# A change to a kernel

A Trainium2 kernel in raw Bass. Each change is traced through the code before it is run; then its result is given, and at the end why.

## The kernel

This version passes the check below. Parts that the changes do not touch are left out, as marked.

~~~python
from contextlib import ExitStack
import concourse.bass as bass
import numpy as np
from concourse import mybir
ALU = mybir.AluOpType
ACT = mybir.ActivationFunctionType
F32 = mybir.dt.float32
BF16 = mybir.dt.bfloat16
AX_X = mybir.AxisListType.X
ds = bass.ds
B, CH, IMG, PATCH = 16, 3, 96, 16
SIDE = IMG // PATCH
S = SIDE * SIDE
T = B * S
PD = PATCH * PATCH * CH
D = 192
P = 128
TP = 96
NT = T // TP
KP, KC = 96, D // 96
HB = B // 2
TH = HB * S
PK = PD // P
DI = 2 * D
DC = DI // P
NS = 16
CONV = 4
E = 8
NH, DH = 12, 16
GI = 3
GT = GI * S
NG = -(-B // GI)
HG = 4
HA = NH // HG
EPS = 1e-5
BIG = float(2.0 ** 100)
LIMIT = 10.0
SILU_LIMIT = LIMIT / (1.0 + float(np.exp(-LIMIT)))
EXP_SAFE = 30.0
QUAD = 4
WORK, DECAY = 5, 3
SLOTS = P
CHUNK = 256
ROW = 512
EXP_MAX = T // SLOTS + 1
SPLIT_EARLY = 5
SPLIT_MID = 7
SPLIT_FIRST = 3
RANK_AT = 64
NQ = NS // QUAD
UNITS = DC * 2 * NQ
TAB = "natural_log_exp_and_others"
class Layer:
    def __init__(self, hid, top, shared):
        self.hid, self.top, self.shared = hid, top, shared
        self.chunks = hid // CHUNK
        self.first = -(-T // SLOTS) if shared else 0
        self.routed = (top * T + E * (SLOTS - 1)) // SLOTS
        self.tiles = self.first + self.routed
        self.experts = E + shared
        self.a, self.b, self.d = 2 * hid, hid, hid // P * D
        self.cols = self.a + self.b + self.d
LAYERS = (Layer(512, 1, 0), Layer(768, 2, 1))
def group_tokens(g):
    return min(GT, T - g * GT)
def build(nc, a, out):
    with ExitStack() as ctx:
        def sb(name, shape, dt=F32):
            return ctx.enter_context(nc.sbuf_tensor(name, shape, dt))
        sems = {}
        def sem(name):
            if name not in sems:
                sems[name] = ctx.enter_context(nc.semaphore(name))
            return sems[name]
        class Chain:
            def __init__(self, eng, name):
                self.eng, self.s, self.n = eng, sem(name), 0
            def __call__(self, ins, lag=0):
                self.n += 1
                ins.then_inc(self.s, 1)
                if self.n > lag:
                    self.eng.wait_ge(self.s, self.n - lag)
        ps = ctx.enter_context(nc.psum_tensor("ps", [P, 8, 512], F32))
# ... lines 84 to 92 left out
        L0, L1 = LAYERS
        X0, Y0 = 0, (L1.experts - 1) * L1.cols
        big = sb("big", [P, Y0 + L0.experts * L0.cols])
# ... lines 96 to 101 left out
        def carve(cols, rows=P):
            nonlocal o
            o += cols
            return big[0:rows, o - cols:o]
        U = QUAD * TH
# ... lines 107 to 142 left out
        at = o
# ... lines 144 to 148 left out
        at = o
# ... lines 150 to 162 left out
        kbd_at = Y0 - HA * HG * T
        kbd = big[:, kbd_at:Y0].rearrange("p (a j t) -> p a j t", a=HA, j=HG)
        class Tiles:
            def __init__(self, at):
                nonlocal o
                o = at
                self.row = carve(NT * ROW // 2, TP).bitcast(BF16).rearrange("p (n c) -> p n c", n=NT)
                self.xt = carve(2 * ROW // 2).bitcast(BF16).rearrange("p (r c) -> p r c", r=2)
                self.xT = carve(2 * ROW // 2).bitcast(BF16).rearrange("p (r k m) -> p r k m", r=2, k=4)
                self.gs = carve(2 * CHUNK).rearrange("p (r c) -> p r c", r=2)
                self.up = carve(2 * CHUNK).rearrange("p (r c) -> p r c", r=2)
                self.hf = carve(2 * CHUNK).rearrange("p (r c) -> p r c", r=2)
                self.hb = carve(2 * CHUNK).bitcast(BF16).rearrange("p (r w c) -> p r w c", r=2, w=2)
                self.hT = carve(2 * CHUNK).bitcast(BF16).rearrange("p (r k m) -> p r k m", r=2, k=4)
                self.ot = carve(2 * D).rearrange("p (r d) -> p r d", r=2)
                self.back = [big[0:TP, at + NT * D * k:at + NT * D * (k + 1)].rearrange("p (n d) -> p n d", n=NT)
                             for k in range(3)]
        tiles_cols = NT * ROW // 2 + 4 * ROW // 2 + 10 * CHUNK + 2 * D
        tl = (Tiles(Y0 - tiles_cols), Tiles(Y0 + L1.cols))
        early = min(Y0 - tiles_cols, kbd_at) // L1.cols
        wr = sb("wr", [KP, 2, KC, E])
        rb = sb("rb", [TP, 2, E])
        cst = sb("cst", [TP, 8 + EXP_MAX + E * E + L1.tiles])
        first = cst[:, 0:8]
        steps = cst[:, 8:8 + EXP_MAX]
        before = cst[:, 8 + EXP_MAX:8 + EXP_MAX + E * E].rearrange("p (e f) -> p e f", e=E)
        numbers = cst[:, 8 + EXP_MAX + E * E:]
        tri = sb("tri", [TP, 2, TP], BF16)
        identb = sb("identb", [P, P], BF16)
        rt = sb("rt", [TP, 11, NT, E])
        zrow = rt[:].rearrange("p r n e -> p (r n e)")[:, 0:ROW // 2].bitcast(BF16)
        rs = sb("rs", [TP, 4, NT])
        rk = sb("rk", [TP, 2, NT])
        slotf = sb("slotf", [TP, NT])
        te_pairs = sb("te_pairs", [TP, 24])
        slot = sb("slot", [TP, 2, 2, NT], mybir.dt.uint32)
# ... lines 199 to 201 left out
        tei = sb("tei", [TP, 2, 2, 24], mybir.dt.int32)
        mp = sb("mp", [TP, NT])
        block = ctx.enter_context(nc.Block())
        xs_d = [nc.dram_tensor(f"sorted{n}", (LAYERS[n].tiles * SLOTS, ROW), BF16, kind="Internal").ap() for n in range(2)]
        od_d = [nc.dram_tensor(f"made{n}", (LAYERS[n].tiles * SLOTS, D), F32, kind="Internal").ap() for n in range(2)]
        per_half = DC * NQ
        c_units = list(range(NQ)) + list(range(per_half - 1, per_half - 1 + NQ))
        def half(ap, n):
            return ap[:, n * TH:(n + 1) * TH]
        def ge(eng, s, value):
            if not isinstance(value, int) or value > 0:
                eng.wait_ge(s, value)
        def all_stored(eng, L):
            for par in range(2):
                eng.wait_ge(sem(f"od{L}_{par}"), 16 * ((LAYERS[L].tiles + 1 - par) // 2))
        def sweep(eng, L, step, peel):
            lay = LAYERS[L]
            for n in range(lay.first + peel):
                step(n, n % 2)
            start = lay.first + peel
            rounds = (lay.tiles - start - 3) // 2
            with eng.Fori(0, rounds) as i:
                for t in range(2):
                    step(2 * i + (start + t), (start + t) % 2)
            for n in range(start + 2 * rounds, lay.tiles):
                step(n, n % 2)
        @block.sync
        def _(sp):
            def load(dst, name, key=None):
                sp.dma_start(dst, a[name]).then_inc(sem("ld_" + (key or name)), 16)
            load(wp, "wp")
            load(gin[:], "gin")
            for n in range(2):
                sp.dma_start(xT[:, :, n * TH:(n + 1) * TH], a["xT"][:, :, n * TH:(n + 1) * TH]).then_inc(
                    sem(f"ld_xT{n}"), 16)
            load(win, "win")
            load(wconv[:], "wconv", "small")
            load(bconv[:], "bconv", "small")
            load(bdt[:], "bdt", "small")
            load(negA[:], "alog", "small")
            load(dskip[:], "dskip", "small")
            load(wbc, "wbc", "proj")
            load(wdt, "wdt", "proj")
            load(sel, "sel", "proj")
            load(wout, "wout", "proj")
            landed = [0, 0]
            pieces = 0
            def load_expert(L, e):
                nonlocal pieces
                lay = LAYERS[L]
                src = a[f"ex{L}"][e]
                dst = wf32[L][:, e, :]
                sp.dma_start(dst[:, 0:lay.a], src[:, 0:lay.a]).then_inc(sem(f"ld_ex{pieces // 2 % 2}"), 16)
                for n in range(2):
                    ge(sp, sem("land_used"), pieces - 1)
                    sp.dma_start(land[:, n, 0:lay.b], src[:, lay.a + n * lay.b:lay.a + (n + 1) * lay.b]).then_inc(
                        sem(f"ld_land{n}"), 16)
                    pieces += 1
                sp.dma_start(dst[:, lay.a + lay.b:], src[:, 2 * lay.a:]).then_inc(sem(f"ld_ex{(pieces // 2 - 1) % 2}"), 16)
            for e in range(3):
                load_expert(0, e)
            load(wr[:], "wr")
            load(rb[:], "rb", "wr")
            load(cst[:], "cst", "wr")
            load(tri[:], "tri", "wr")
            load(identb[:], "identb", "wr")
            sp.wait_ge(sem("zrow"), 1)
            for L in range(2):
                n = LAYERS[L].tiles * SLOTS // TP
                sp.dma_start(xs_d[L].rearrange("(n p) c -> p n c", p=TP),
                             zrow.unsqueeze(1).to_broadcast([TP, n, ROW])).then_inc(sem(f"cleared{L}"), 16)
            for e in range(3, E):
                load_expert(0, e)
            sp.wait_ge(sem("mo_mm"), NT)
            for e in range(early):
                load_expert(1, e)
            sp.wait_ge(sem("s_mm"), NG * HA)
            for e in range(early, L1.experts):
                load_expert(1, e)
            for i in range(NT):
                sp.wait_ge(sem("h_final"), i + 1)
                sp.dma_start(out[i * TP:(i + 1) * TP, :], h[:, i, :]).then_inc(sem("stored"), 16)
            sp.wait_ge(sem("stored"), 16 * NT)
        @block.tensor
        def _(pe):
            def mm(o_, l, r, start, stop):
                return nc.tensor.matmul(o_, l, r, start=start, stop=stop)
# ... lines 289 to 334 left out
            def spread(bank, row, hf):
                return mm(ps[:, bank, 0:TH], sel[:, row, :], half(bcp, hf), True, True)
# ... lines 337 to 344 left out
            def spread_c(n):
                hf, s = n // NS, n % NS
                if n >= 2:
                    pe.wait_ge(sem("cb_ready"), n - 1)
                spread(4 + n % 2, NS + s, hf).then_inc(sem("c_mm"), 1)
# ... lines 350 to 358 left out
            LAG = 3
# ... lines 360 to 391 left out
            def experts(L):
                lay, t = LAYERS[L], tl[L]
                CH = lay.chunks
# ... lines 395 to 465 left out
                def step(n, par):
                    if isinstance(n, int) and n == lay.first:
                        pe.wait_ge(sem(f"te_ready{L}"), 1)
                    if isinstance(n, int):
                        recent = [expert(n - b) if n >= b else 0 for b in range(3)]
                    else:
                        if par == (lay.first + 2) % 2:
                            in_loop[:] = four(n)
                        at = 2 + (par - lay.first) % 2
                        recent = [in_loop[at], in_loop[at - 1], in_loop[at - 2]]
                    e = recent[0]
                    pe.wait_ge(sem("land_used"), 2 * e + 2 * (1 + L * E))
                    for c in range(CH):
                        q = CH * n + c
                        gate_up(n, par, c, e)
                        if c == 0 and not (isinstance(n, int) and n == lay.tiles - 1):
                            turn_x(n + 1, 1 - par)
                        if not isinstance(n, int) or q >= 2:
                            turn_h(q - 2, (CH * par + c) % 2)
                        if not isinstance(n, int) or q >= 3:
                            back = -((c - 3) // CH)
                            down(q - 3, (CH * par + c + 1) % 2, n - back, (par + back) % 2, (c - 3) % CH, recent[back])
                    if L == 1 and isinstance(n, int) and n == 0:
                        rank(1)
                sweep(pe, L, step, 2)
                Q = CH * lay.tiles
# ... lines 492 to 511 left out
            for g in range(NG):
                G = group_tokens(g)
# ... lines 514 to 520 left out
            def scores(g, aa):
                G, n = group_tokens(g), HA * g + aa
                pe.wait_ge(sem("kbd_done"), aa + 1)
                ge(pe, sem("max_done"), n - 1)
                c = slice(g * GT, g * GT + G)
                mm(ps[0:G, n % 2, 0:HG * GT].rearrange("p (j t) -> p j t", j=HG)[:, :, 0:G], qT[:, aa, c],
                   kbd[:, aa, :, c], True, True).then_inc(sem("s_mm"), 1)
            def minus_maxima(g):
                G = group_tokens(g)
# ... lines 530 to 534 left out
            def scores_turned(g, aa):
                G, n = group_tokens(g), HA * g + aa
                pe.wait_ge(sem("qbd_done"), g + 1)
                ge(pe, sem("p_done"), n - 2)
                mm(ps[0:G, 2 + n % 3, 0:HG * GT].rearrange("p (j t) -> p j t", j=HG)[:, :, 0:G],
                   kT[:, aa, g * GT:g * GT + G], qbd[:, g % 2, aa, :, 0:G], True, True).then_inc(sem("st_mm"), 1)
# ... lines 541 to 549 left out
            def spread_sums(g):
                G = group_tokens(g)
                pe.wait_ge(sem("yu_done"), g + 1)
                ge(pe, sem("sums_read"), g)
                mm(ps[:, 7, 0:HA * GT].rearrange("p (a t) -> p a t", a=HA)[:, :, 0:G], sums, yu[:, g % 2, :, 0:G],
                   True, True).then_inc(sem("sums_mm"), 1)
# ... lines 556 to 582 left out
        def _(act):
            link = Chain(act, "act_chain")
            def load(dst, name, key=None):
                act.dma_start(dst, a[name]).then_inc(sem("ld_" + (key or name)), 16)
# ... lines 587 to 591 left out
            def rsqrt(dst, src, tmp, scale):
                link(nc.scalar.activation(tmp, src, ACT.Ln, bias=eps_tile[:, 0:1], scale=scale))
                return nc.scalar.activation(dst, tmp, ACT.Exp, scale=-0.5)
# ... lines 595 to 605 left out
            def norm(L):
                act.wait_ge(sem("ln_var"), L + 1)
                rsqrt(rstd[:], mv[:, :, 1], lnv[:], 1.0).then_inc(sem("ln_rstd"), 1)
                for n in range(2):
                    act.wait_ge(sem("ln_tr"), 2 * L + n + 1)
                    nc.scalar.activation(xnT[:, :, n * TH:(n + 1) * TH], ps[0:KP, 2 * n:2 * n + KC, 0:TH],
                                         ACT.Copy).then_inc(sem("ln_xnT"), 1)
# ... lines 613 to 651 left out
            def experts(L):
                lay, t = LAYERS[L], tl[L]
                CH = lay.chunks
                x_rows = xs_d[L].rearrange("(n p) c -> n p c", p=P)
                o_rows = od_d[L].rearrange("(n p) c -> n p c", p=P)
                def tile(rows, n):
                    return rows[n] if isinstance(n, int) else rows[ds(n, 1)].rearrange("o p c -> p (o c)")
                def load_x(n, par):
                    if isinstance(n, int) and (n >= lay.tiles or n in (lay.first, lay.first + 1)):
                        return
                    act.dma_start(t.xt[:, par, :], tile(x_rows, n)).then_inc(sem(f"ld_xt{L}_{par}"), 16)
                def turned_x(n, par):
                    act.wait_ge(sem(f"tx_mm{L}"), n + 1)
                    nc.scalar.activation(t.xT[:, par].rearrange("p k m -> p (k m)"),
                                         ps[:, 6, 0:ROW // 2].bitcast(BF16), ACT.Copy).then_inc(sem(f"xT_done{L}"), 1)
                    load_x(n + 2, par)
                def turned_h(q, r):
                    act.wait_ge(sem(f"th_mm{L}"), q + 1)
                    nc.scalar.activation(t.hT[:, r].rearrange("p k m -> p (k m)"),
                                         ps[:, 2 + r, 0:CHUNK].bitcast(BF16), ACT.Copy).then_inc(sem(f"hT_done{L}"), 1)
                def store(n, par):
                    act.wait_ge(sem(f"o_done{L}"), n + 1)
                    act.dma_start(tile(o_rows, n), t.ot[:, par, :]).then_inc(sem(f"od{L}_{par}"), 16)
                if lay.first:
                    act.wait_ge(sem(f"cleared{L}"), 16)
                    act.wait_ge(sem(f"rows{L}"), 1)
                    act.dma_start(xs_d[L][0:T].rearrange("(n p) c -> p n c", p=TP), t.row[:]).then_inc(sem(f"in_order{L}"), 16)
                    act.wait_ge(sem(f"in_order{L}"), 16)
                    load_x(0, 0)
                    load_x(1, 1)
                turned_x(0, 0)
                def step(n, par):
                    for c in range(CH):
                        q, r = CH * n + c, (CH * par + c) % 2
                        act.wait_ge(sem(f"gu_mm{L}"), q + 1)
                        ge(act, sem(f"h_split{L}"), q - 1)
                        nc.scalar.activation(t.gs[:, r, :], ps[:, r, 0:CHUNK], ACT.Silu).then_inc(sem(f"silu_done{L}"), 1)
                        if c == 0 and not (isinstance(n, int) and n == lay.tiles - 1):
                            turned_x(n + 1, 1 - par)
                        if not isinstance(n, int) or q >= 2:
                            turned_h(q - 2, r)
                        if c == CH - 1 and not (isinstance(n, int) and n < 2):
                            store(n - 2, par)
                sweep(act, L, step, 2)
                for q in range(CH * lay.tiles - 2, CH * lay.tiles):
                    turned_h(q, q % 2)
                for n in range(lay.tiles - 2, lay.tiles):
                    store(n, n % 2)
                if lay.first:
                    all_stored(act, L)
                    act.dma_start(t.back[2], od_d[L][0:T].rearrange("(n p) c -> p n c", p=TP)).then_inc(
                        sem(f"back_shared{L}"), 16)
            norm(1)
            act.wait_ge(sem("route_x0"), 1)
            nc.scalar.activation(rt[:, 1], rt[:, 0], ACT.Exp).then_inc(sem("route_exp0"), 1)
            experts(0)
            act.preload_act_table_set(TAB)
            act.wait_ge(sem("d_mm0"), L0.tiles)
            load(wqk, "wqk", "attn")
            load(wv, "wv", "attn")
# ... lines 712 to 723 left out
            for g in range(NG):
                G = group_tokens(g)
# ... lines 726 to 728 left out
            def outputs(g):
                G = group_tokens(g)
# ... lines 731 to 735 left out
            for g in range(NG):
                G = group_tokens(g)
# ... lines 738 to 755 left out
        def _(pool):
            PV = nc.gpsimd
            link = Chain(pool, "pool_chain")
            pieces = 0
            def split(L, e):
                nonlocal pieces
                lay = LAYERS[L]
                pool.wait_ge(sem(f"ld_ex{pieces // 2 % 2}"), 32 * (pieces // 4 + 1))
                for lo, hi in ((0, lay.a), (lay.a + lay.b, lay.cols)):
                    last = PV.tensor_tensor(wpair[L][:, e, lo:hi, 0], wf32[L][:, e, lo:hi], wpair[L][:, e, lo:hi, 1],
                                            ALU.subtract)
                link(last)
                for n in range(2):
                    pool.wait_ge(sem(f"ld_land{n}"), 16 * (pieces // 2 + 1))
                    f = land[:, n, 0:lay.b]
                    high = f.bitcast(BF16).rearrange("p (c w) -> p c w", w=2)[:, :, 1]
                    at = 2 * lay.a + n * lay.b
                    link(PV.tensor_scalar(wflat[L][0:64, e, at:at + lay.b], high[0:64], 1.0, 0.0, ALU.mult, ALU.add))
                    last = PV.tensor_tensor(wflat[L][64:128, e, at:at + lay.b], f[64:128], high[64:128], ALU.subtract)
                    last.then_inc(sem("land_used"), 1)
                    pieces += 1
                    pool.wait_ge(sem("land_used"), pieces)
            def sort(L):
                lay, t = LAYERS[L], tl[L]
                pool.wait_ge(sem(f"cleared{L}"), 16)
                pool.wait_ge(sem(f"rows{L}"), 1)
                pool.wait_ge(sem(f"slots{L}"), 1)
                for k in range(lay.top):
                    for i in range(NT):
                        PV.indirect_dma_start(out=xs_d[L], out_offset=bass.IndirectOffsetOnAxis(
                            ap=slot[:, L, k, i:i + 1], axis=0), in_=t.row[:, i, :],
                            in_offset=None).then_inc(sem(f"sorted{L}"), 16)
                pool.wait_ge(sem(f"sorted{L}"), 16 * lay.top * NT)
                for n in range(lay.first, lay.first + 2):
                    ge(pool, sem(f"tx_mm{L}"), n - 1)
                    pool.dma_start(t.xt[:, n % 2, :], xs_d[L][n * P:(n + 1) * P]).then_inc(sem(f"ld_sorted{L}"), 16)
            def bring_back(L):
                lay, t = LAYERS[L], tl[L]
                all_stored(pool, L)
                for i in range(NT):
                    for k in range(lay.top):
                        PV.indirect_dma_start(out=t.back[k][:, i, :], out_offset=None, in_=od_d[L],
                                              in_offset=bass.IndirectOffsetOnAxis(ap=slot[:, L, k, i:i + 1], axis=0)
                                              ).then_inc(sem(f"back{L}"), 16)
            PV.memset(zrow, 0.0).then_inc(sem("zrow"), 1)
            split(0, 0)
            pool.wait_ge(sem("tok_mm"), NT)
            pool.wait_ge(sem("r_in"), 1)
            PV.memset(xpad[:, :, :, 0:CONV - 1], 0.0).then_inc(sem("pads_clear"), 1)
            PV.memset(dA_flat.rearrange("p (b t) -> p b t", t=S)[:, :, 0:1], 0.0).then_inc(sem("rings_clear"), 1)
            for e in range(1, SPLIT_EARLY):
                split(0, e)
# ... lines 808 to 826 left out
            PV.memset(qbd, 0.0)
            pool.wait_ge(sem("back_used0"), 1)
            PV.memset(kbd, 0.0).then_inc(sem("attn_consts"), 1)
            pool.wait_ge(sem("back0"), 16 * NT)
            for e in range(SPLIT_FIRST, L1.experts):
                split(1, e)
            sort(1)
            bring_back(1)
        @block.vector
        def _(dve):
            link = Chain(dve, "dve_chain")
            V = nc.vector
# ... lines 839 to 854 left out
            def norm(L):
                for i in range(NT):
                    last = V.bn_stats(bn[:, i, :], h[:, i, :])
                link(last)
                for i in range(NT):
                    last = V.bn_aggr(mv[:, i, :], bn[:, i, :])
                last.then_inc(sem("ln_var"), 1)
                dve.wait_ge(sem("ln_rstd"), L + 1)
                for i in range(NT):
                    V.tensor_scalar(xn[:, i, :], h[:, i, :], mv[:, i, 0:1], rstd[:, i:i + 1], ALU.subtract,
                                    ALU.mult).then_inc(sem("ln_xn"), 1)
# ... lines 866 to 887 left out
            def two(ap):
                return ap.rearrange("p (n t) -> p n t", n=2)
# ... lines 890 to 907 left out
            def scan(u):
                dve.wait_ge(sem("dA_ready"), u + 1)
                dve.wait_ge(sem("dbx_done"), 2 * u + 2)
                w = work[:, u % WORK].rearrange("p q t -> p (q t)")
                V.tensor_tensor_scan(w, dA[:, u % DECAY].rearrange("p q t -> p (q t)"), w, 0.0, ALU.mult,
                                     ALU.add).then_inc(sem("scan_done"), 1)
# ... lines 914 to 941 left out
            def rows(L):
                r, half_row = tl[L].row, ROW // 2
                dve.wait_ge(sem("ln_xn"), NT * (2 * L + 2))
                link(V.tensor_copy(r[:, :, 0:D], xn[:]))
                link(V.tensor_tensor(r[:, :, half_row:half_row + D], xn[:], r[:, :, 0:D], ALU.subtract))
                V.tensor_copy(r[:, :, D:half_row], r[:, :, P:D])
                V.tensor_copy(r[:, :, half_row + D:], r[:, :, half_row + P:half_row + D]).then_inc(sem(f"rows{L}"), 1)
            def experts(L, between_tiles=None):
                lay, t = LAYERS[L], tl[L]
                CH = lay.chunks
                def made(n, par):
                    dve.wait_ge(sem(f"d_mm{L}"), n + 1)
                    ge(dve, sem(f"od{L}_{par}"), 8 * n - 8 * par)
                    V.tensor_copy(t.ot[:, par, :], ps[:, 4 + par, 0:D]).then_inc(sem(f"o_done{L}"), 1)
                def step(n, par):
                    for c in range(CH):
                        q, r = CH * n + c, (CH * par + c) % 2
                        up_ps = ps[:, r, CHUNK:2 * CHUNK]
                        dve.wait_ge(sem(f"silu_done{L}"), q + 1)
                        if L == 1:
                            V.tensor_scalar(t.up[:, r, :], up_ps, LIMIT, -LIMIT, ALU.min,
                                            ALU.max).then_inc(sem(f"up_done{L}"), 1)
                            dve.wait_ge(sem(f"up_done{L}"), q + 1)
                        if L == 1:
                            V.scalar_tensor_tensor(t.hf[:, r, :], t.gs[:, r, :], SILU_LIMIT, t.up[:, r, :], ALU.min,
                                                   ALU.mult).then_inc(sem(f"h_made{L}"), 1)
                            dve.wait_ge(sem(f"h_made{L}"), q + 1)
                        else:
                            V.tensor_tensor(t.hf[:, r, :], up_ps, t.gs[:, r, :], ALU.mult).then_inc(sem(f"up_done{L}"), 1)
                            dve.wait_ge(sem(f"up_done{L}"), q + 1)
                        ge(dve, sem(f"th_mm{L}"), q - 1)
                        V.tensor_copy(t.hb[:, r, 0, :], t.hf[:, r, :]).then_inc(sem(f"h_high{L}"), 1)
                        dve.wait_ge(sem(f"h_high{L}"), q + 1)
                        V.tensor_tensor(t.hb[:, r, 1, :], t.hf[:, r, :], t.hb[:, r, 0, :],
                                        ALU.subtract).then_inc(sem(f"h_split{L}"), 1)
                        back = -((c - 3) // CH)
                        if (c - 3) % CH == CH - 1 and not (isinstance(n, int) and n < back):
                            made(n - back, (par + back) % 2)
                    if between_tiles and isinstance(n, int) and n == 0:
                        between_tiles()
                sweep(dve, L, step, 2)
                for n in range((CH * lay.tiles - 3) // CH, lay.tiles):
                    made(n, n % 2)
            def bcast(ap):
                return ap.unsqueeze(2).to_broadcast([TP, NT, E])
            def bcast_e(ap):
                return ap.unsqueeze(1).to_broadcast([TP, NT, E])
            def pick(dst, value, top, tmp, best):
                link(V.tensor_tensor(tmp, value, top, ALU.is_ge))
                link(V.tensor_tensor(tmp, tmp, bcast_e(first), ALU.mult))
                link(V.tensor_reduce(best, tmp, AX_X, ALU.max))
                link(V.tensor_tensor(dst, tmp, bcast(best), ALU.is_equal))
            def sums(dst, src, tmp):
                link(V.tensor_tensor(tmp, src[0], src[1], ALU.mult))
                link(V.tensor_reduce(dst, tmp, AX_X, ALU.add))
            def choose(L, picks):
                if len(picks) == 1:
                    V.tensor_copy(chosen[:], picks[0]).then_inc(sem(f"chosen{L}"), 1)
                else:
                    V.tensor_tensor(chosen[:], picks[0], picks[1], ALU.add).then_inc(sem(f"chosen{L}"), 1)
            def slots(L, picks):
                lay = LAYERS[L]
                dve.wait_ge(sem(f"rank_mm{L}"), 1)
                rank_ps = ps[0:TP, 7, RANK_AT:RANK_AT + NT * E].rearrange("p (n e) -> p n e", n=NT)
                count_ps = ps[0:TP, 7, RANK_AT + NT * E:RANK_AT + (NT + 1) * E]
                link(V.tensor_tensor(te[:, :, 0:EXP_MAX], count_ps.unsqueeze(2).to_broadcast([TP, E, EXP_MAX]),
                                     steps.unsqueeze(1).to_broadcast([TP, E, EXP_MAX]), ALU.is_gt))
                link(V.tensor_reduce(tef[:, 0:E], te[:, :, 0:EXP_MAX], AX_X, ALU.add))
                sums(tef[:, E:2 * E], (before, tef[:, 0:E].unsqueeze(1).to_broadcast([TP, E, E])), te[:, :, 0:E])
                start = tef[:, E:2 * E]
                link(V.scalar_tensor_tensor(rt[:, 0], start.unsqueeze(1).to_broadcast([TP, NT, E]), float(SLOTS),
                                            rank_ps, ALU.mult, ALU.add))
                for k, sel_k in enumerate(picks):
                    sums(slotf[:], (sel_k, rt[:, 0]), rt[:, 1])
                    last = V.tensor_scalar(slot[:, L, k, :], slotf[:], float(lay.first * SLOTS), None, ALU.add)
                    if k < lay.top - 1:
                        link(last)
                last.then_inc(sem(f"slots{L}"), 1)
                J = lay.routed
                tj = te[:, :, 0:J]
                link(V.tensor_tensor(tj, numbers[:, 0:J].unsqueeze(1).to_broadcast([TP, E, J]),
                                     start.unsqueeze(2).to_broadcast([TP, E, J]), ALU.is_ge))
                link(V.tensor_reduce(tef[:, 0:J], tj.rearrange("p e j -> p j e"), AX_X, ALU.add))
                link(V.tensor_scalar(tef[:, 0:J], tef[:, 0:J], float(lay.experts - E - 1), None, ALU.add))
                link(V.tensor_copy(tei[:, L, 0, lay.first:lay.tiles], tef[:, 0:J]))
                link(V.scalar_tensor_tensor(te_pairs[:, 0:J - 1], tef[:, 1:J], float(lay.experts), tef[:, 0:J - 1], ALU.mult, ALU.add))
                V.scalar_tensor_tensor(tei[:, L, 1, lay.first:lay.tiles - 3], te_pairs[:, 2:J - 1], float(lay.experts ** 2),
                                       te_pairs[:, 0:J - 3], ALU.mult, ALU.add).then_inc(sem(f"te_ready{L}"), 1)
            logits = ps[0:TP, 7, 0:NT * E].rearrange("p (n e) -> p n e", n=NT)
            norm(1)
            rows(0)
            dve.wait_ge(sem("cleared0"), 16)
            dve.wait_ge(sem("cleared1"), 16)
            dve.wait_ge(sem("route_mm0"), 1)
            link(V.tensor_tensor(rt[:, 2], logits, bcast_e(rb[:, 0, :]), ALU.add))
            link(V.tensor_reduce(rs[:, 0], rt[:, 2], AX_X, ALU.max))
            V.tensor_tensor(rt[:, 0], rt[:, 2], bcast(rs[:, 0]), ALU.subtract).then_inc(sem("route_x0"), 1)
            dve.wait_ge(sem("route_exp0"), 1)
            link(V.tensor_reduce(rs[:, 2], rt[:, 1], AX_X, ALU.max))
# ... lines 1041 to 1073 left out
            def queries(g):
                G = group_tokens(g)
# ... lines 1076 to 1082 left out
            def divide(g):
                G = group_tokens(g)
# ... lines 1085 to 1124 left out
            link(V.tensor_reduce(rs[:, 0], rt[:, 0], AX_X, ALU.max))
            pick(rt[:, 10], rt[:, 0], bcast(rs[:, 0]), rt[:, 1], rs[:, 1])
            choose(1, [rt[:, 9], rt[:, 10]])
            def weights():
                slots(1, [rt[:, 9], rt[:, 10]])
                sums(rs[:, 0], (rt[:, 9], rt[:, 5]), rt[:, 1])
                sums(rs[:, 1], (rt[:, 10], rt[:, 5]), rt[:, 2])
                link(V.tensor_tensor(rs[:, 2], rs[:, 0], rs[:, 1], ALU.add))
                link(V.tensor_scalar(rs[:, 2], rs[:, 2], 1e-6, None, ALU.max))
                link(V.reciprocal(rs[:, 3], rs[:, 2]))
                for k in range(2):
                    link(V.tensor_tensor(rk[:, k], rs[:, k], rs[:, 3], ALU.mult))
            experts(1, weights)
            g1, g2, shared = tl[1].back
            dve.wait_ge(sem("back_shared1"), 16)
            for i in range(NT):
                last = V.tensor_tensor(h[:, i, :], shared[:, i, :], h[:, i, :], ALU.add)
            link(last)
            for i in range(NT):
                for k, g in enumerate((g1, g2)):
                    dve.wait_ge(sem("back1"), 16 * 2 * NT)
                    last = V.scalar_tensor_tensor(h[:, i, :], g[:, i, :], rk[:, k, i:i + 1], h[:, i, :], ALU.mult, ALU.add)
                    if k == 0:
                        link(last)
                last.then_inc(sem("h_final"), 1)
def kernel(**inputs):
    import numpy as _np
    import concourse.bacc as _bacc
# ... lines 1153 to 1156 left out
    def rows(w, p):
        return w.reshape(w.shape[0] // p, p, w.shape[1]).transpose(1, 0, 2)
    def col(v):
        return v.reshape(-1, P).T
    def every(v):
        return _np.broadcast_to(v, (TP,) + v.shape)
# ... lines 1163 to 1181 left out
    def both(shared, routed):
        return _np.concatenate([f[shared][None], f[routed]], 0)
    def experts(gate, up, down):
        n, hid = gate.shape[0], gate.shape[2]
        gu = _np.stack([gate.reshape(n, D, -1, CHUNK), up.reshape(n, D, -1, CHUNK)], 3).reshape(n, D, 2 * hid)
        dn = down.reshape(n, hid // P, P, D).transpose(0, 2, 1, 3).reshape(n, P, -1)
        return _np.concatenate([gu[:, 0:P], _np.concatenate([gu[:, P:], gu[:, P:]], 1), dn], 2)
    steps = SLOTS * _np.arange(EXP_MAX)
    before = (_np.arange(E)[None, :] < _np.arange(E)[:, None]).reshape(-1)
    cst = _np.concatenate([_np.arange(E, 0, -1), steps, before, _np.arange(LAYERS[1].tiles)]).astype(_np.float32)
    tri = _np.stack([_np.triu(_np.ones((TP, TP)), 1), _np.ones((TP, TP))], 1).astype(_ml.bfloat16)
    arrays = {
        "wp": rows(f["L0_tok_W_proj"].T, P), "gin": col(f["L0_tok_g_in"]),
# ... lines 1195 to 1202 left out
        "wout": rows(f["L0_attn_W_out"].T, P),
        "wr": _np.stack([rows(f["L0_ffn_router_w"], KP), rows(f["L1_ffn_gate_w"], KP)], 1),
        "rb": every(_np.stack([f["L0_ffn_router_b"], f["L1_ffn_gate_bias"]], 0)),
        "cst": every(cst), "tri": tri, "identb": _np.eye(P, dtype=_ml.bfloat16),
        "wqk": rows(wqk.reshape(D, -1), KP), "wv": rows(wqkv[:, 2 * D:], KP), "wpr": rows(wpr.reshape(-1, D), P),
        "sums": sums.reshape(P, P), "qmask": qmask, "kmask": kmask,
        "ex0": experts(f["L0_ffn_w1"], f["L0_ffn_w2"], f["L0_ffn_w3"]),
# ... lines 1210 to 1213 left out
    args = {k[3:]: nc.dram_tensor(k, v.shape, _mybir.dt.from_np(v.dtype), kind="ExternalInput").ap()
            for k, v in arrays.items()}
    out = nc.dram_tensor("out_0", (T, D), _mybir.dt.float32, kind="ExternalOutput").ap()
# ... lines 1217 to 1220 left out
~~~

## The check

Each version is built for the chip and then run in the instruction-level simulator with its race detector on. The run must end, and the outputs must be finite and agree with the reference within bounds. A version can fail by a data race, a semaphore race, a deadlock, NaN or inf, wrong values, a read of memory that it has not written, or a refusal by the build. The simulator fills memory that was never written with NaN and refuses most reads of bytes that still belong to an earlier tile.

## Change 1, to the kernel above

~~~diff
--- before.py
+++ after.py
@@ -42,6 +42,7 @@
 SLOTS = P
 CHUNK = 256
 ROW = 512
+TAGGED = ROW + 4
 EXP_MAX = T // SLOTS + 1
 SPLIT_EARLY = 5
 SPLIT_MID = 7
@@ -163,11 +164,12 @@
         kbd_at = Y0 - HA * HG * T
         kbd = big[:, kbd_at:Y0].rearrange("p (a j t) -> p a j t", a=HA, j=HG)
         class Tiles:
-            def __init__(self, at):
+            def __init__(self, at, top, width):
                 nonlocal o
                 o = at
-                self.row = carve(NT * ROW // 2, TP).bitcast(BF16).rearrange("p (n c) -> p n c", n=NT)
-                self.xt = carve(2 * ROW // 2).bitcast(BF16).rearrange("p (r c) -> p r c", r=2)
+                self.rows = carve(top * NT * width // 2, TP).bitcast(BF16).rearrange("p (k n c) -> p k n c", k=top, n=NT)
+                self.row = self.rows[:, 0]
+                self.xt = carve(2 * width // 2).bitcast(BF16).rearrange("p (r c) -> p r c", r=2)
                 self.xT = carve(2 * ROW // 2).bitcast(BF16).rearrange("p (r k m) -> p r k m", r=2, k=4)
                 self.gs = carve(2 * CHUNK).rearrange("p (r c) -> p r c", r=2)
                 self.up = carve(2 * CHUNK).rearrange("p (r c) -> p r c", r=2)
@@ -176,23 +178,26 @@
                 self.hT = carve(2 * CHUNK).bitcast(BF16).rearrange("p (r k m) -> p r k m", r=2, k=4)
                 self.ot = carve(2 * D).rearrange("p (r d) -> p r d", r=2)
                 self.back = [big[0:TP, at + NT * D * k:at + NT * D * (k + 1)].rearrange("p (n d) -> p n d", n=NT)
-                             for k in range(3)]
-        tiles_cols = NT * ROW // 2 + 4 * ROW // 2 + 10 * CHUNK + 2 * D
-        tl = (Tiles(Y0 - tiles_cols), Tiles(Y0 + L1.cols))
+                             for k in range(2)]
+        tiles_cols = NT * ROW // 2 + 2 * ROW + 10 * CHUNK + 2 * D
+        tl = (Tiles(Y0 - tiles_cols, 1, ROW), Tiles(Y0 + L1.cols, 2, TAGGED))
+        shared = carve(NT * D, TP).rearrange("p (n d) -> p n d", n=NT)
         early = min(Y0 - tiles_cols, kbd_at) // L1.cols
         wr = sb("wr", [KP, 2, KC, E])
         rb = sb("rb", [TP, 2, E])
-        cst = sb("cst", [TP, 8 + EXP_MAX + E * E + L1.tiles])
+        cst = sb("cst", [TP, 8 + EXP_MAX + E * E + L1.tiles + 2 * NT])
         first = cst[:, 0:8]
         steps = cst[:, 8:8 + EXP_MAX]
         before = cst[:, 8 + EXP_MAX:8 + EXP_MAX + E * E].rearrange("p (e f) -> p e f", e=E)
         numbers = cst[:, 8 + EXP_MAX + E * E:]
+        places = cst[:, 8 + EXP_MAX + E * E + L1.tiles:].rearrange("p (k n) -> p k n", k=2)
         tri = sb("tri", [TP, 2, TP], BF16)
         identb = sb("identb", [P, P], BF16)
         rt = sb("rt", [TP, 11, NT, E])
-        zrow = rt[:].rearrange("p r n e -> p (r n e)")[:, 0:ROW // 2].bitcast(BF16)
+        tags = sb("tags", [P, 2, 2])
+        tag_to = sb("tag_to", [P, 2], mybir.dt.uint32)
+        tag_w = sb("tag_w", [P, 2])
         rs = sb("rs", [TP, 4, NT])
-        rk = sb("rk", [TP, 2, NT])
         slotf = sb("slotf", [TP, NT])
         te_pairs = sb("te_pairs", [TP, 24])
         slot = sb("slot", [TP, 2, 2, NT], mybir.dt.uint32)
@@ -202,8 +207,9 @@
         tei = sb("tei", [TP, 2, 2, 24], mybir.dt.int32)
         mp = sb("mp", [TP, NT])
         block = ctx.enter_context(nc.Block())
-        xs_d = [nc.dram_tensor(f"sorted{n}", (LAYERS[n].tiles * SLOTS, ROW), BF16, kind="Internal").ap() for n in range(2)]
+        xs_d = [nc.dram_tensor(f"sorted{n}", (LAYERS[n].tiles * SLOTS, (ROW, TAGGED)[n] // 2), F32, kind="Internal").ap() for n in range(2)]
         od_d = [nc.dram_tensor(f"made{n}", (LAYERS[n].tiles * SLOTS, D), F32, kind="Internal").ap() for n in range(2)]
+        by_token = nc.dram_tensor("by_token", (2 * T + L1.routed * SLOTS, D), F32, kind="Internal").ap()
         per_half = DC * NQ
         c_units = list(range(NQ)) + list(range(per_half - 1, per_half - 1 + NQ))
         def half(ap, n):
@@ -265,11 +271,8 @@
             load(cst[:], "cst", "wr")
             load(tri[:], "tri", "wr")
             load(identb[:], "identb", "wr")
-            sp.wait_ge(sem("zrow"), 1)
             for L in range(2):
-                n = LAYERS[L].tiles * SLOTS // TP
-                sp.dma_start(xs_d[L].rearrange("(n p) c -> p n c", p=TP),
-                             zrow.unsqueeze(1).to_broadcast([TP, n, ROW])).then_inc(sem(f"cleared{L}"), 16)
+                sp.dma_start(xs_d[L], a["blank"][0:LAYERS[L].tiles * SLOTS, 0:(ROW, TAGGED)[L] // 2]).then_inc(sem(f"cleared{L}"), 16)
             for e in range(3, E):
                 load_expert(0, e)
             sp.wait_ge(sem("mo_mm"), NT)
@@ -278,6 +281,16 @@
             sp.wait_ge(sem("s_mm"), NG * HA)
             for e in range(early, L1.experts):
                 load_expert(1, e)
+            for k in range(2):
+                sp.wait_ge(sem(f"od1_{k}"), 16 * ((L1.first + 1 - k) // 2))
+            sp.dma_start(shared, od_d[1][0:T].rearrange("(n p) c -> p n c", p=TP)).then_inc(sem("ld_shared"), 16)
+            for par in range(2):
+                sp.wait_ge(sem(f"placed{par}"), 16 * (L1.routed // 2))
+            for n in range(2):
+                for k in range(2):
+                    m = n * (NT // 2)
+                    sp.dma_start(tl[1].back[k][:, m:m + NT // 2, :], by_token[k * T + n * TH:k * T + (n + 1) * TH].rearrange(
+                        "(n p) c -> p n c", p=TP)).then_inc(sem(f"back1_{n}"), 16)
             for i in range(NT):
                 sp.wait_ge(sem("h_final"), i + 1)
                 sp.dma_start(out[i * TP:(i + 1) * TP, :], h[:, i, :]).then_inc(sem("stored"), 16)
@@ -659,11 +672,13 @@
                 def load_x(n, par):
                     if isinstance(n, int) and (n >= lay.tiles or n in (lay.first, lay.first + 1)):
                         return
-                    act.dma_start(t.xt[:, par, :], tile(x_rows, n)).then_inc(sem(f"ld_xt{L}_{par}"), 16)
+                    act.dma_start(t.xt[:, par, :].bitcast(F32), tile(x_rows, n)).then_inc(sem(f"ld_xt{L}_{par}"), 16)
                 def turned_x(n, par):
                     act.wait_ge(sem(f"tx_mm{L}"), n + 1)
                     nc.scalar.activation(t.xT[:, par].rearrange("p k m -> p (k m)"),
                                          ps[:, 6, 0:ROW // 2].bitcast(BF16), ACT.Copy).then_inc(sem(f"xT_done{L}"), 1)
+                    if L == 1 and not (isinstance(n, int) and n < lay.first):
+                        act.wait_ge(sem("tag_read"), n - (lay.first - 1))
                     load_x(n + 2, par)
                 def turned_h(q, r):
                     act.wait_ge(sem(f"th_mm{L}"), q + 1)
@@ -675,7 +690,9 @@
                 if lay.first:
                     act.wait_ge(sem(f"cleared{L}"), 16)
                     act.wait_ge(sem(f"rows{L}"), 1)
-                    act.dma_start(xs_d[L][0:T].rearrange("(n p) c -> p n c", p=TP), t.row[:]).then_inc(sem(f"in_order{L}"), 16)
+                    act.dma_start(xs_d[L][0:T, 0:ROW // 2].rearrange("(n p) c -> p n c", p=TP),
+                                  t.row[:, :, 0:ROW].bitcast(F32)).then_inc(sem(f"in_order{L}"), 16)
+                    nc.scalar.activation(t.rows[:, 1, :, 0:ROW], t.row[:, :, 0:ROW], ACT.Copy).then_inc(sem("row_twice"), 1)
                     act.wait_ge(sem(f"in_order{L}"), 16)
                     load_x(0, 0)
                     load_x(1, 1)
@@ -690,17 +707,15 @@
                             turned_x(n + 1, 1 - par)
                         if not isinstance(n, int) or q >= 2:
                             turned_h(q - 2, r)
-                        if c == CH - 1 and not (isinstance(n, int) and n < 2):
+                        if c == CH - 1 and (n >= 2 if isinstance(n, int) else True) and (
+                                L == 0 or isinstance(n, int) and n < lay.first + 2):
                             store(n - 2, par)
                 sweep(act, L, step, 2)
                 for q in range(CH * lay.tiles - 2, CH * lay.tiles):
                     turned_h(q, q % 2)
-                for n in range(lay.tiles - 2, lay.tiles):
-                    store(n, n % 2)
-                if lay.first:
-                    all_stored(act, L)
-                    act.dma_start(t.back[2], od_d[L][0:T].rearrange("(n p) c -> p n c", p=TP)).then_inc(
-                        sem(f"back_shared{L}"), 16)
+                if L == 0:
+                    for n in range(lay.tiles - 2, lay.tiles):
+                        store(n, n % 2)
             norm(1)
             act.wait_ge(sem("route_x0"), 1)
             nc.scalar.activation(rt[:, 1], rt[:, 0], ACT.Exp).then_inc(sem("route_exp0"), 1)
@@ -783,12 +798,12 @@
                 for k in range(lay.top):
                     for i in range(NT):
                         PV.indirect_dma_start(out=xs_d[L], out_offset=bass.IndirectOffsetOnAxis(
-                            ap=slot[:, L, k, i:i + 1], axis=0), in_=t.row[:, i, :],
+                            ap=slot[:, L, k, i:i + 1], axis=0), in_=t.rows[:, k, i, :].bitcast(F32),
                             in_offset=None).then_inc(sem(f"sorted{L}"), 16)
                 pool.wait_ge(sem(f"sorted{L}"), 16 * lay.top * NT)
                 for n in range(lay.first, lay.first + 2):
                     ge(pool, sem(f"tx_mm{L}"), n - 1)
-                    pool.dma_start(t.xt[:, n % 2, :], xs_d[L][n * P:(n + 1) * P]).then_inc(sem(f"ld_sorted{L}"), 16)
+                    pool.dma_start(t.xt[:, n % 2, :].bitcast(F32), xs_d[L][n * P:(n + 1) * P]).then_inc(sem(f"ld_sorted{L}"), 16)
             def bring_back(L):
                 lay, t = LAYERS[L], tl[L]
                 all_stored(pool, L)
@@ -797,7 +812,6 @@
                         PV.indirect_dma_start(out=t.back[k][:, i, :], out_offset=None, in_=od_d[L],
                                               in_offset=bass.IndirectOffsetOnAxis(ap=slot[:, L, k, i:i + 1], axis=0)
                                               ).then_inc(sem(f"back{L}"), 16)
-            PV.memset(zrow, 0.0).then_inc(sem("zrow"), 1)
             split(0, 0)
             pool.wait_ge(sem("tok_mm"), NT)
             pool.wait_ge(sem("r_in"), 1)
@@ -830,8 +844,15 @@
             pool.wait_ge(sem("back0"), 16 * NT)
             for e in range(SPLIT_FIRST, L1.experts):
                 split(1, e)
+            pool.wait_ge(sem("row_twice"), 1)
             sort(1)
-            bring_back(1)
+            def place(n, par):
+                pool.wait_ge(sem("o_done1"), n + 1)
+                PV.indirect_dma_start(out=by_token, out_offset=bass.IndirectOffsetOnAxis(ap=tag_to[:, par:par + 1], axis=0),
+                                      in_=tl[1].ot[:, par, :], in_offset=None).then_inc(sem(f"placed{par}"), 16)
+            with pool.Fori(0, L1.routed // 2) as i:
+                for t in range(2):
+                    place(2 * i + (L1.first + t), (L1.first + t) % 2)
         @block.vector
         def _(dve):
             link = Chain(dve, "dve_chain")
@@ -945,14 +966,31 @@
                 link(V.tensor_copy(r[:, :, 0:D], xn[:]))
                 link(V.tensor_tensor(r[:, :, half_row:half_row + D], xn[:], r[:, :, 0:D], ALU.subtract))
                 V.tensor_copy(r[:, :, D:half_row], r[:, :, P:D])
-                V.tensor_copy(r[:, :, half_row + D:], r[:, :, half_row + P:half_row + D]).then_inc(sem(f"rows{L}"), 1)
+                V.tensor_copy(r[:, :, half_row + D:ROW], r[:, :, half_row + P:half_row + D]).then_inc(sem(f"rows{L}"), 1)
             def experts(L, between_tiles=None):
                 lay, t = LAYERS[L], tl[L]
                 CH = lay.chunks
                 def made(n, par):
                     dve.wait_ge(sem(f"d_mm{L}"), n + 1)
-                    ge(dve, sem(f"od{L}_{par}"), 8 * n - 8 * par)
-                    V.tensor_copy(t.ot[:, par, :], ps[:, 4 + par, 0:D]).then_inc(sem(f"o_done{L}"), 1)
+                    if L == 0 or isinstance(n, int) and n < lay.first + 2:
+                        ge(dve, sem(f"od{L}_{par}"), 8 * n - 8 * par)
+                    else:
+                        dve.wait_ge(sem(f"placed{par}"), 8 * n - (8 * lay.first + 8 * ((lay.first + par) % 2)))
+                    if L == 0 or isinstance(n, int) and n < lay.first:
+                        V.tensor_copy(t.ot[:, par, :], ps[:, 4 + par, 0:D]).then_inc(sem(f"o_done{L}"), 1)
+                    else:
+                        V.tensor_scalar(t.ot[:, par, :], ps[:, 4 + par, 0:D], tag_w[:, par:par + 1], None,
+                                        ALU.mult).then_inc(sem(f"o_done{L}"), 1)
+                def read_tags(n, par):
+                    dve.wait_ge(sem(f"tx_mm{L}"), n + 1)
+                    V.tensor_copy(tags[:, par, :], t.xt[:, par, ROW:TAGGED].bitcast(F32)).then_inc(sem("tag_read"), 1)
+                def use_tags(n, par):
+                    dve.wait_ge(sem("tag_read"), n - (lay.first - 1))
+                    if not (isinstance(n, int) and n < lay.first + 2):
+                        dve.wait_ge(sem(f"placed{par}"), 8 * n - (8 * lay.first + 8 * ((lay.first + par) % 2)))
+                    V.tensor_copy(tag_w[:, par:par + 1], tags[:, par, 1:2])
+                    V.tensor_copy(tag_to[:, par:par + 1], tags[:, par, 0:1]).then_inc(sem("tag_moved"), 1)
+                    dve.wait_ge(sem("tag_moved"), n - (lay.first - 1))
                 def step(n, par):
                     for c in range(CH):
                         q, r = CH * n + c, (CH * par + c) % 2
@@ -974,12 +1012,19 @@
                         dve.wait_ge(sem(f"h_high{L}"), q + 1)
                         V.tensor_tensor(t.hb[:, r, 1, :], t.hf[:, r, :], t.hb[:, r, 0, :],
                                         ALU.subtract).then_inc(sem(f"h_split{L}"), 1)
+                        if L == 1 and c == 0:
+                            if not (isinstance(n, int) and n <= lay.first):
+                                use_tags(n - 1, 1 - par)
+                            if not isinstance(n, int) or lay.first <= n + 1 < lay.tiles:
+                                read_tags(n + 1, 1 - par)
                         back = -((c - 3) // CH)
                         if (c - 3) % CH == CH - 1 and not (isinstance(n, int) and n < back):
                             made(n - back, (par + back) % 2)
-                    if between_tiles and isinstance(n, int) and n == 0:
-                        between_tiles()
+                    if between_tiles and isinstance(n, int):
+                        between_tiles(n)
                 sweep(dve, L, step, 2)
+                if L == 1:
+                    use_tags(lay.tiles - 1, (lay.tiles - 1) % 2)
                 for n in range((CH * lay.tiles - 3) // CH, lay.tiles):
                     made(n, n % 2)
             def bcast(ap):
@@ -1030,8 +1075,6 @@
             logits = ps[0:TP, 7, 0:NT * E].rearrange("p (n e) -> p n e", n=NT)
             norm(1)
             rows(0)
-            dve.wait_ge(sem("cleared0"), 16)
-            dve.wait_ge(sem("cleared1"), 16)
             dve.wait_ge(sem("route_mm0"), 1)
             link(V.tensor_tensor(rt[:, 2], logits, bcast_e(rb[:, 0, :]), ALU.add))
             link(V.tensor_reduce(rs[:, 0], rt[:, 2], AX_X, ALU.max))
@@ -1125,28 +1168,33 @@
             link(V.tensor_reduce(rs[:, 0], rt[:, 0], AX_X, ALU.max))
             pick(rt[:, 10], rt[:, 0], bcast(rs[:, 0]), rt[:, 1], rs[:, 1])
             choose(1, [rt[:, 9], rt[:, 10]])
-            def weights():
-                slots(1, [rt[:, 9], rt[:, 10]])
+            def behind(n):
+                if n == L1.tiles - 3:
+                    dve.wait_ge(sem("ld_shared"), 16)
+                    last = V.tensor_tensor(h[:], h[:], shared, ALU.add)
+                    link(last)
+                if n != 0:
+                    return
                 sums(rs[:, 0], (rt[:, 9], rt[:, 5]), rt[:, 1])
                 sums(rs[:, 1], (rt[:, 10], rt[:, 5]), rt[:, 2])
                 link(V.tensor_tensor(rs[:, 2], rs[:, 0], rs[:, 1], ALU.add))
                 link(V.tensor_scalar(rs[:, 2], rs[:, 2], 1e-6, None, ALU.max))
                 link(V.reciprocal(rs[:, 3], rs[:, 2]))
+                tag = [tl[1].rows[:, k, :, ROW:TAGGED].bitcast(F32) for k in range(2)]
                 for k in range(2):
-                    link(V.tensor_tensor(rk[:, k], rs[:, k], rs[:, 3], ALU.mult))
-            experts(1, weights)
-            g1, g2, shared = tl[1].back
-            dve.wait_ge(sem("back_shared1"), 16)
-            for i in range(NT):
-                last = V.tensor_tensor(h[:, i, :], shared[:, i, :], h[:, i, :], ALU.add)
-            link(last)
-            for i in range(NT):
-                for k, g in enumerate((g1, g2)):
-                    dve.wait_ge(sem("back1"), 16 * 2 * NT)
-                    last = V.scalar_tensor_tensor(h[:, i, :], g[:, i, :], rk[:, k, i:i + 1], h[:, i, :], ALU.mult, ALU.add)
+                    V.tensor_copy(tag[k][:, :, 0], places[:, k])
+                    last = V.tensor_tensor(tag[k][:, :, 1], rs[:, k], rs[:, 3], ALU.mult)
+                link(last)
+                slots(1, [rt[:, 9], rt[:, 10]])
+            experts(1, behind)
+            for n in range(2):
+                dve.wait_ge(sem(f"back1_{n}"), 32)
+                part = slice(n * (NT // 2), (n + 1) * (NT // 2))
+                for k in range(2):
+                    last = V.tensor_tensor(h[:, part, :], tl[1].back[k][:, part, :], h[:, part, :], ALU.add)
                     if k == 0:
                         link(last)
-                last.then_inc(sem("h_final"), 1)
+                last.then_inc(sem("h_final"), NT // 2)
 def kernel(**inputs):
     import numpy as _np
     import concourse.bacc as _bacc
@@ -1188,7 +1236,12 @@
         return _np.concatenate([gu[:, 0:P], _np.concatenate([gu[:, P:], gu[:, P:]], 1), dn], 2)
     steps = SLOTS * _np.arange(EXP_MAX)
     before = (_np.arange(E)[None, :] < _np.arange(E)[:, None]).reshape(-1)
-    cst = _np.concatenate([_np.arange(E, 0, -1), steps, before, _np.arange(LAYERS[1].tiles)]).astype(_np.float32)
+    cst = _np.concatenate([_np.arange(E, 0, -1), steps, before, _np.arange(LAYERS[1].tiles)])
+    places = _np.arange(2 * T).reshape(2, NT, TP).transpose(2, 0, 1).reshape(TP, -1)
+    cst = _np.concatenate([every(cst), places], 1).astype(_np.float32)
+    slots = LAYERS[1].tiles * SLOTS
+    blank = _np.zeros((slots, TAGGED // 2), _np.float32)
+    blank[LAYERS[1].first * SLOTS:, ROW // 2] = 2 * T + _np.arange(LAYERS[1].routed * SLOTS)
     tri = _np.stack([_np.triu(_np.ones((TP, TP)), 1), _np.ones((TP, TP))], 1).astype(_ml.bfloat16)
     arrays = {
         "wp": rows(f["L0_tok_W_proj"].T, P), "gin": col(f["L0_tok_g_in"]),
@@ -1203,7 +1256,7 @@
         "wout": rows(f["L0_attn_W_out"].T, P),
         "wr": _np.stack([rows(f["L0_ffn_router_w"], KP), rows(f["L1_ffn_gate_w"], KP)], 1),
         "rb": every(_np.stack([f["L0_ffn_router_b"], f["L1_ffn_gate_bias"]], 0)),
-        "cst": every(cst), "tri": tri, "identb": _np.eye(P, dtype=_ml.bfloat16),
+        "cst": cst, "blank": blank, "tri": tri, "identb": _np.eye(P, dtype=_ml.bfloat16),
         "wqk": rows(wqk.reshape(D, -1), KP), "wv": rows(wqkv[:, 2 * D:], KP), "wpr": rows(wpr.reshape(-1, D), P),
         "sums": sums.reshape(P, P), "qmask": qmask, "kmask": kmask,
         "ex0": experts(f["L0_ffn_w1"], f["L0_ffn_w2"], f["L0_ffn_w3"]),
~~~

### Trace

1. Hunks in order.
- `TAGGED = ROW + 4` = 516 bf16 columns, 258 fp32.
- `Tiles` takes `top, width`; `rows` [96, top, NT, width], `xt` widened, `back` cut to 2; new `shared` after `tl[1]`.
- `cst` gains 2*NT columns, `places`; `zrow` and `rk` go; `tags`, `tag_to`, `tag_w` come.
- `xs_d` becomes F32; new DRAM `by_token`.
- sync: clears from `blank`; new tail loads on `od1_k`, `placed{par}`, `back1_n`.
- act: bitcasts, `tag_read` wait, `row_twice`, stores cut for L1.
- pool: scatter from `rows`, `row_twice` wait, `place` loop replaces `bring_back(1)`.
- vector: `rows` end bound, `made`, `read_tags`, `use_tags`, two waits on `cleared` removed, `behind`, new tail.
- host: `places`, `blank`.

2. Constants. T = 16*36 = 576, NT = 6, TH = 288. L1: first = ceil(576/128) = 5; routed = (2*576 + 8*127)//128 = 2168//128 = 16; tiles = 21; experts 9; chunks 3. L0: first 0, routed (576+1016)//128 = 12, tiles 12, chunks 2.

3. Space. L1.cols = 1536+768+6*192 = 3456; L0.cols = 1024+512+768 = 2304. Y0 = 8*3456 = 27648; big = 27648 + 8*2304 = 46080 columns = 184320 bytes. `tl[1]` starts at 31104: rows 2*6*516//2 = 3096, xt 516, xT 512, 10*256 = 2560 across gs, up, hf, hb, hT (5 × 512), ot 384; ends 31104+7068 = 38172; `shared` 1152 to 39324, inside big. `back` for tl[1]: at+0..1152 and 1152..2304, overlapping `rows`. Does `back` load precede the last read of `rows`? `rows` is read by the scatter, complete before `sorted1`; tiles computed after, so `placed` closes it. For `tl[0]`: tiles_cols = 6*512//2 = 1536, 2*512 = 1024, 2560, 384: 5504. Carved: 1536+512+512+2560+384 = 5504, same.
What else lives beyond 38172..39324? Attention buffers (wqk, wv, qT) are in left-out carves and may lie in that region, as `o` for them is not printed. `tl[1]` formerly ended at 31104+1536+512+512+2560+384 = 36608; the growth is 2716 columns. At the `shared` load, tile 5 onward is running, so attention is done; the `ot`, `xt` and `rows` writes come after norm of layer-1 FFN on vector. Only unseen scratch needed during the experts matters, and the L1 weight 8 at 27648..31104 ends before. This part cannot be seen.

4. Small tensors: `cst` grows 12 columns, `numbers = cst[:, 8+EXP_MAX+64:]` is now L1.tiles+12 wide, but uses are `numbers[:, 0:J]`, J ≤ 16, so harmless. `places` starts after L1.tiles: correct. Host `cst`: `every(cst)` broadcast (96, n), `places` from (2,6,96) to (96,12): places[p,k,n] = k*576 + n*96 + p. Good. `every` is defined earlier. Is `load(cst[:], "cst", "wr")` awaited before its readers? `first`/`steps` were read under the `wr` load already, all earlier on vector.

5. `blank` is (21*128, 258); `a["blank"][0:rows, 0:256]` for L0 has 1536 rows, strided source; destination (1536,256). Legal. L1: all 258. Per-queue descriptor counts: k = 16 for both, at most a few hundred each. Column ROW//2 = 256 gets 1152 + index for rows ≥ 640; column 257 stays 0. `by_token` rows 2*576 + 16*128 = 3200; max index 1152+2047 = 3199. In bounds and unique.

6. Removed `cleared0`/`cleared1` waits on vector: they protected `rt` while `zrow` was read. `zrow` no longer exists, so the reason is gone. `sort` still waits `cleared{L}`. Sync no longer waits `zrow`; nobody else waits that name in the printed lines. `rt` is first written by vector.

7. Row tags. `rows` in vector writes `r[:, :, 0:512]` of rows 0. For L1 `tl[1].row` width 516. The fourth copy is `half_row + D:ROW` = 448..512 from 384..448: 64 columns. Good. `t.row[:, :, 0:ROW].bitcast(F32)` reinterprets a last dim 512 with row stride 516, both even; offset k*3096 and n*516 are even. ACT copies bf16 to `t.rows[:, 1, :, 0:ROW]`: Copy through fp32 is exact. `row_twice` increments; pool waits 1 before sort(1). Tags: `behind(0)` writes `rows[:, k, :, 512:516]` as fp32 columns 0 and 1. Indices [96, NT, 2] stride.

8. Does `behind(0)` reach before `slots`? The tag ops: two `V.tensor_copy` and two tensor_tensor; `link(last)` waits the last. Chain `link` counts only that one, and the earlier copies carry no increment. Are they covered for pool? Pool waits `slots1`, incremented by a later vector op; vector is strict FIFO and completes in order, and the passing code relies on the same shape (`rows`: third copy without increment then `rows{L}`). In `rows` the copy of `D:half_row` has no increment and the scatter and act read it after `rows{L}`. That shows the detector accepts in-order completion on vector. `rs[:, 3]` was linked.

9. `rs[:,0]`, `rs[:,1]` in `behind` are summed before `slots`; `slots` uses rt[:,0], rt[:,1], slotf. `sums(rs[:,0], (rt9, rt5), rt1)`: rt[:,1] scratch; `rt5` not changed. rt[:,9], [:,10] kept. `slots` linked `sums` with rt[:,1]. No overlap.
Is `te_ready1` delayed into a cycle? Tensor waits `te_ready1` at n == 5; vector's `behind(0)` runs after vector step 0. `rank(1)` runs on tensor at the end of its step 0. Vector step 0 needs silu 0..2, gate_up of tile 0, all before rank(1). Same placement as before.

10. Sweep for L1: peel 2, static n 0..6; start 7; rounds = (21-7-3)//2 = 5; loop 7..16; static 17..20. In the loop `step(2*i + 7, 1)`, `(2*i+8, 0)`.

11. `read_tags(n+1)`: called in step n with c == 0 when 5 ≤ n+1 < 21 or in loop. Step 4 reads tile 5, ..., step 19 reads 20: 16 reads, tag_read = 16 final. It waits `tx_mm1 ≥ n+1` for tile n, meaning tensor has transposed xt, which waited the load. `tx_mm1` unseen in turn_x but act's `turned_x` waits `tx_mm ≥ n+1` for tile n. So xt data is visible transitively, provided turn_x waits the load. For n = 5, 6, the load was `ld_sorted1` from pool; turn_x is left out but must wait it.
Act: `turned_x(n)` for n ≥ 5 waits `tag_read ≥ n - 4`: tile 5 needs 1. Then load_x(n+2) overwrites xt parity n%2. Good. For tile 3 and 4, load_x returns for 5 and 6; pool loads 5 and 6 into xt parity 1, 0 after tx_mm ≥ 4, 5. Untagged tiles hold columns 512..515 loaded from xs_d rows, where blank provides zeros; nothing reads them.

12. Deadlock check between act and vector. Act in step n at c == 0 issues silu(3n), then `turned_x(n+1)`, which waits tag_read ≥ n+1-4. Vector in step n c == 0: waits silu(3n), h_split, `use_tags(n-1)`, `read_tags(n+1)`. Tag n+1 is the (n-3)th. Equal to n-3. Matches. Act's tx_mm(n+1) is issued by tensor in step n after gate_up c=0. Vector h_split at c=0 waits `th_mm ≥ q-1`: tensor turn_h(q-2) at step q; turn_h in tensor needs h_split(q-2). Fine. Vector use_tags(n-1) before read_tags(n+1): for n-1 ≥ 7 it waits `placed{par}` ≥ 8*(n-1) - (40 + 8*((5+par)%2)).

13. Evaluate: tile m, par = m%2. m=7, par 1: (5+1)%2 = 0, 56-40 = 16: one placed with par 1 (tile 5). m=8, par 0: (5)%2 = 1, 64-48 = 16: tile 6. m=9: 32. Correct: tag_to[par] is overwritten only once place(m-2) is complete. When does use_tags(m) run? In vector step m+1, c == 0. place(m-2) needs `o_done1 ≥ m-1`, made(m-2). made(n-back): back = -((c-3)//3): c=0,1,2 gives 1; (c-3)%3 == 2 at c = 2. So made(n-1) runs at step n, c=2. made(m-2) ran at step m-1. Good, so use_tags(m) at step m+1 waits a place whose made came two steps earlier; tag_w[par] for tile m set at step m+1 c=0, made(m) at step m+1 c=2. Order right: use_tags(m) before made(m), and after made(m-2).

14. `tags[:, par]` hazards: read_tags(n+1) at step n writes tags[(n+1)%2] after use_tags(n-1) at the same parity moved it. use_tags waits `tag_moved ≥ (n-1)-4`, its own count. tag_moved: tile 5 → 1. First use_tags at n = 6 (n <= 5 is skipped): tile 5; last step 20: tile 19; then use_tags(20) outside: 16 total. Good. The tag_w copy has no increment but is followed by tag_to copy, whose semaphore is waited; in-order. read_tags' own result is waited in use_tags by `tag_read ≥ n-4`. At step n=5, read_tags(6) follows without use_tags: tags[0] vs tags[1], fine; step 6: use_tags(5), read_tags(7) into parity 1. Good.

15. Pool: place(5) waits `o_done1 ≥ 6`. o_done follows made(5), later than tag_moved(5) on the same engine, so tag_to is visible. The ot read needs completion before made(7): made waits `placed1 ≥ 16`. made(5), made(6): `od1_par ≥ 8n - 8par`: n=5 par 1: 32 = tiles 1, 3 stored; n=6 par 0: 48 = tiles 0, 2, 4. Act stores: at step n's last c for n = 2..6, store(n-2): 0..4. All five. Good. made(n<5) plain copy.
Sync waits `od1_0 ≥ 16*((5+1)//2)=48`, `od1_1 ≥ 16*(5//2)=32`... the formula (L1.first+1-k)//2: k=0: 3; k=1: 5//2 = 2. Good.

16. `placed{par}` waits at register values. Only one increment source per parity, and each vector wait comes before the next could be issued, since place(m) needs o_done of made(m), which waited place(m-2). Place at parity 1 with target 16 then cannot mix with the next. In the pool Fori, place expression `2*i + (5+t)`: `o_done1 ≥ n+1`. Sixteen trips: 8 rounds × 2. placed totals 16*8 = 128; sync waits 16*(16//2) = 128. Fine.

17. Deadlock over `ld_shared`: `behind(18)` (tiles-3 = 18) on vector waits `ld_shared`, from sync after L1's experts are loaded and `od1` of tile 4, stored at act step 6. Sync up to that load depends on nothing that vector does after `behind(18)`. `load_expert` waits `land_used` from pool split, run before sort(1). Fine. Vector's `h` update: h read by others? out-stores wait h_final. `behind(n)` is called for each static step; 18 is static. xn was made earlier.

18. Tail: back1_n gets 2 DMAs × 16 = 32; vector waits 32 total. `by_token[k*T + n*288 : ...]` as (3,96,192), into back[k][:, 3n:3n+3, :]. T rows are all written since every (token,k) is placed once. `link(last)` between k. `h_final` += 3 twice: sync waits i+1 up to 6; 1 and 2 are met by 3. Compute increments of 3: the pages say compute semaphores increment by 1, with "Can increment by 1" in the rule. Does that forbid 3? DMA ones step 16 and DMA over-multiples exist. The Trainium skill states "compute semaphores by 1", but nothing printed shows a build refusal for a larger step. This stays the riskiest form point.

19. Back writes versus readers of `rows`: sync waited `placed` only; pool's scatter of `rows` ended before `sorted1`, then xt, tile results, placed: transitive. act's `in_order1` DMA read `row` and its completion was waited by act. back[1] spans columns 1152..2304 of the tile region, inside rows (3096); never reaches xt. Fine.

20. `tag_to` with uint32 conversion from fp32 copy: values below 3200, exact. NaN danger: pad slots get weight 0 from blank and a by_token row past 1152, unused. Tag columns written into xs_d via indirect DMA of [96, 258] fp32 with `bitcast(F32)`; the in-order DMA for the shared tiles writes only 0:256, leaving the tag columns clear. In `load_x`, loads of all 258 columns fit xt [128, 516] bf16. turn_x must read only the first 512 of xt; it is left out and unchanged, so if it slices `xt[:, par, k*128...]` over 4 blocks it is safe.

21. L0 via `sort(0)`: `rows[:, 0]` with top 1 and width 512; the fp32 view equals xs_d 256 wide. `bring_back(0)` still uses back[0]. `tl[0].back` has two, enough.

22. Concern: ACT copy `rows[:, 1, :, 0:ROW]` writes 3D bf16, at fixed region beyond the old `row`. Vector tag writes go to 512:516, disjoint columns. `rows[:,1]` region 1548..3096 from 31104 was formerly xt and xT etc.; earlier tenants would be attention buffers dead by then, as those tile buffers were written at similar times. act's write follows its `rows1` wait, and tensor's last attention reads precede norm on vector.

23. Forecast: every count closes. The riskiest new access is the overwrite of `tag_to[:, par]` under a running scatter, closed by `dve.wait_ge(sem(f"placed{par}"), 8 * n - (8 * lay.first + 8 * ((lay.first + par) % 2)))`. Remaining doubts are the unseen tenants of columns 36608..39324 and the step-of-3 increment. A pass is expected.

Verdict before the run: it passes the check (chance of passing: 70 in 100).

### Result

The version failed with a data race.

~~~text
RaceCondition: Single-core race (core 0)
WRITE(big) without proper synchronization with prior op READ(big) that updates od1_0 to 48, but this WRITE only waited on od1_0 >= 32. The prior op is SDMA packets on HWDGE queue of Activation (qActDynamicHW) engines 0,1,2,3,4,5,6,7,8,9,10,11,12,13,14,15 (#45 on engine 0).
Prior Instruction I-5141 : ACT DMACopy wait:S[o_done1]>=5 out=[dt.float32@made1_set+98304:[[192, 128], [1, 192]]] in=[dt.float32@big_set+37788:[[46080, 128], [1, 192]]] queue=qActDynamicHW mode=Copy oob_is_err=True cce_op=AluOpType.bypass single_packet=False ant_dge_precooked=True  update:S[od1_0]+=16
Current Instruction I-6895 : DVE TensorScalarPtr wait:S[placed0]>=R[DVE_tmp_6861] out=[dt.float32@big_set+37788:[[46080, 128], [1, 192]]] in=[dt.float32@ps_set+2048:[[4096, 128], [1, 192]], dt.float32@tag_w_set:[[2, 128], [1, 1]]] op0=AluOpType.mult reverse0=False op1=AluOpType.bypass reverse1=False apply_transpose=False is_tensor_scalar_addr=False is_scalar_tensor_tensor=False is_tensor_tensor_scan=False negate_second_output=False  update:S[o_done1]++1
~~~

## Trying a fix

The prior op is the Activation queue's store of tile 4 from `ot[:, 0]`, released by `o_done1` >= 5 and raising `od1_0` to 48. The current op is Vector's `tensor_scalar` into that buffer; it knows only `od1_0` >= 32. `sweep` peels steps 0 to 6, and `made` runs one tile behind, so the static steps end with `made(5)`. Tile 6 comes from loop step 7 as a register expression, so `isinstance(n, int)` is false and the new `else` waits `placed0` >= 48 - 48 = 0. Step 15 took tile 6 as static. A repair must supply `od1_0` >= 48 before that write. The `else` branch is the place, since both static and register numbers pass there; each parity's final store total is constant. Other printed boundary counts of `placed` hold.

~~~diff
--- before.py
+++ after.py
@@ -976,4 +976,5 @@
                         ge(dve, sem(f"od{L}_{par}"), 8 * n - 8 * par)
                     else:
+                        dve.wait_ge(sem(f"od{L}_{par}"), 16 * ((lay.first + 1 - par) // 2))
                         dve.wait_ge(sem(f"placed{par}"), 8 * n - (8 * lay.first + 8 * ((lay.first + par) % 2)))
                     if L == 0 or isinstance(n, int) and n < lay.first:
~~~

Parity 0 now waits for 48 and parity 1 for 32, the totals of the five stores, so tile 4's read ends before tile 6 is written. No deadlock should follow: the store of tile 4 needs `made(4)`, one loop-free step earlier, and nothing from `made(6)`. Later waits find the counts already met. The remaining risk lies after tile 6: the scatters to `by_token`, the tail loads over `rows`, and the increment of 3. Chance of passing: 77 in 100.

The patched version passed the check.

The run confirms that the added wait cures the race; the version was not run on a chip. It restores an order that the kernel had; parity 1's wait repeats the one in `made(5)`. A wait for `od1_0` >= 48 in static `made(5)` should also do, but it was not run.

## Why change 1 failed

An engine may rewrite a buffer only once the DMA that reads it is known to have read it. The Trainium skill's page "DMA: Bandwidth & Descriptors" says that only the full semaphore count shows that all of a DMA's data has landed, and so that its source has been read. Before the change, `ge(dve, sem(f"od{L}_{par}"), 8 * n - 8 * par)` supplied it for register indices too. ACT issues the store before the Silu that `made(6)` depends on, but nothing there waits for its completion, so a chip could store overwritten rows.

The trace in hindsight. Step 15 went wrong: "n=6 par 0: 48 = tiles 0, 2, 4." It assumed that `made(6)` takes the static branch because 6 < `lay.first + 2`, and did not check the type of `n`.

The trace already held the missing pieces. Step 10 put steps 7 to 16 in the loop, and step 13 said "made(n-1) runs at step n". Together they give `made(6)` a non-integer index in the first loop trip. Step 13 evaluated the `placed` formula only from m=7 up, so the zero for tile 6 was never seen. For parity 1, `made(5)` runs in static step 6 and does wait `od1_1` >= 32, so that half of step 15 holds. Step 23's "every count closes" rests on the false half and is false with it.

The doubts of steps 18 and 23, the increment of 3 and the reused columns of `big`, did not come true in the check: the patched version keeps both and passes. That run was in the simulator, not on a chip.

To carry over. Where a branch tests `isinstance(n, int)` and a helper is called with a lagged index such as `n - back`, run the first dynamic trip: a tile numbered below the threshold can still arrive as a register and skip the wait meant for it.
